# A change to a kernel

A Trainium2 kernel in Tile. Each change is traced through the code before it is run; then its result is given, and at the end why.

## The inputs

From the reference program:

~~~python
kernel_name = 'mk_xattn_seq_d2_seqx_r4_96f1b7'
~~~

The reference program's inputs, by name, type and shape:

~~~text
x: float32 [8, 256, 256]
ctx_1024: float32 [8, 256, 256]
L0_xattn_mmha_wq: float32 [256, 256]
L0_xattn_mmha_wq_b: float32 [256]
L0_xattn_mmha_wk: float32 [256, 256]
L0_xattn_mmha_wk_b: float32 [256]
L0_xattn_mmha_wv: float32 [256, 256]
L0_xattn_mmha_wv_b: float32 [256]
L0_xattn_mmha_wo: float32 [256, 256]
L0_xattn_mmha_wo_b: float32 [256]
L0_xattn_mha_wq: float32 [256, 256]
L0_xattn_mha_wq_b: float32 [256]
L0_xattn_mha_wk: float32 [256, 256]
L0_xattn_mha_wk_b: float32 [256]
L0_xattn_mha_wv: float32 [256, 256]
L0_xattn_mha_wv_b: float32 [256]
L0_xattn_mha_wo: float32 [256, 256]
L0_xattn_mha_wo_b: float32 [256]
L0_xattn_ln1_g: float32 [256]
L0_xattn_ln1_b: float32 [256]
L0_xattn_ln2_g: float32 [256]
L0_xattn_ln2_b: float32 [256]
L0_xattn_ln3_g: float32 [256]
L0_xattn_ln3_b: float32 [256]
L0_xattn_ffn_w1: float32 [256, 1024]
L0_xattn_ffn_b1: float32 [1024]
L0_xattn_ffn_w2: float32 [1024, 256]
L0_xattn_ffn_b2: float32 [256]
L1_xattn_sa_wq: float32 [256, 256]
L1_xattn_sa_bq: float32 [256]
L1_xattn_sa_wk: float32 [256, 256]
L1_xattn_sa_bk: float32 [256]
L1_xattn_sa_wv: float32 [256, 256]
L1_xattn_sa_bv: float32 [256]
L1_xattn_sa_wo: float32 [256, 256]
L1_xattn_sa_bo: float32 [256]
L1_xattn_ca_wq: float32 [256, 256]
L1_xattn_ca_bq: float32 [256]
L1_xattn_ca_wk: float32 [256, 256]
L1_xattn_ca_bk: float32 [256]
L1_xattn_ca_wv: float32 [256, 256]
L1_xattn_ca_bv: float32 [256]
L1_xattn_ca_wo: float32 [256, 256]
L1_xattn_ca_bo: float32 [256]
L1_xattn_ln1_g: float32 [256]
L1_xattn_ln1_b: float32 [256]
L1_xattn_ln2_g: float32 [256]
L1_xattn_ln2_b: float32 [256]
L1_xattn_ln3_g: float32 [256]
L1_xattn_ln3_b: float32 [256]
L1_xattn_router_w: float32 [256, 8]
L1_xattn_router_b: float32 [8]
L1_xattn_e_w1: float32 [8, 256, 1024]
L1_xattn_e_b1: float32 [8, 1024]
L1_xattn_e_w2: float32 [8, 1024, 256]
L1_xattn_e_b2: float32 [8, 256]
~~~

## The kernel

This version passes the check below. Parts that the changes do not touch are left out, as marked.

~~~python
from contextlib import ExitStack
import concourse.bass as bass
import concourse.tile as tile
from concourse import mybir
from concourse.bass import ts
from concourse.masks import make_causal_mask, make_identity
from concourse._compat import with_exitstack
FP = mybir.dt.float32
AF = mybir.ActivationFunctionType
ALU = mybir.AluOpType
AX = mybir.AxisListType
PSUM = bass.MemoryType.PSUM
P = 128
B, S, D = 8, 256, 256
H, DK = 16, 16
NT = S // P
NC = D // P
FF = 1024
NF = FF // P
NE = 8
TILES = B * NT
EPS = 1e-5
MASKED = -1e30
ISQ = 0.25
ATTN = [
# ... lines 26 to 30 left out
V_BQ, V_BK, V_BV = (0, 10, 12, 14), (2, 16, 18, 20), (8, 22, 24, 26)
V_LN, V_B1 = (4, 28, 32, 36, 40), 44
V_FIRST, V_ROWS = 10, 52
LNS = ["L0_xattn_ln1", "L0_xattn_ln2", "L0_xattn_ln3", "L1_xattn_ln1", "L1_xattn_ln2"]
SLOTS_OF = dict(
# ... lines 36 to 39 left out
CAP = B * S
SLOTS = 39 * P
MT = SLOTS // P
EARLY = 6
MA = min(15, -(-(EARLY * 2 * S - NE * (P - 1)) // P))
MB = MT - MA
ROW = D + 2 * NE
CLEAR = 12
EPS_US = 0.02
PAIR_US = 0.3
TURN_US = {"all": 0.1, "rows": 0.21, "columns": 0.145}
TABLE_US = 1.3
STEP = 0.28
class Value:
    def __init__(self, store, name, shape=None, dtype=FP):
        self.store, self.name, self.shape, self.dtype = store, name, shape, dtype
        self.writers, self.readers = [], []
        self.slot = self.tile = None
        self.left, self.free, self.at = 0, 0.0, 0.0
class Piece:
    __slots__ = "engine busy delay emit deps values half kind batch rank then waits ready done".split()
class Plan:
    def __init__(self, stores):
        self.stores = stores
        self.free = {k: [0.0] * n for k, (n, _) in stores.items()}
        self.pieces = []
        self.batch = 0
        self.under_way = None
    def put(self, value, slot, at):
        value.slot, value.free, value.at = slot, at, at
        self.free[value.store][slot] = None
        self.make(value)
        return value
    def make(self, v):
        if v.tile is None:
            v.tile = self.stores[v.store][1](v)
    def add(self, engine, busy, delay, emit, reads=(), writes=(), changes=(), half=None, deps=(), kind=None, rank=None):
        w = Piece()
        w.rank = rank
        w.engine, w.busy, w.delay, w.emit, w.half = engine, busy, delay, emit, half
        w.kind = kind or ("all" if half is None else "rows")
        need = list(deps)
        for v in reads:
            need += v.writers
        for v in changes:
            need += v.writers + v.readers
        for v in writes:
            need += v.readers
        for v in reads:
            v.readers.append(w)
        for v in (*writes, *changes):
            v.writers.append(w)
        w.values = list(dict.fromkeys([*reads, *writes, *changes]))
        if self.under_way is not None:
            w.values.append(self.under_way)
        for v in w.values:
            v.left += 1
        w.deps = list(dict.fromkeys(need))
        w.batch = self.batch
        w.then, w.waits, w.done = [], len(w.deps), None
        w.ready = max((v.at for v in w.values), default=0.0)
        for d in w.deps:
            d.then.append(w)
        self.pieces.append(w)
        return w
    def slots_at(self, pieces):
        need = {}
        for v in dict.fromkeys(v for w in pieces for v in w.values):
            if v.slot is None:
                need[v.store] = need.get(v.store, 0) + 1
        at = 0.0
        for store, n in need.items():
            free = sorted(x for x in self.free[store] if x is not None)
            if len(free) < n:
                return None
            at = max(at, free[n - 1])
        return at
# ... lines 117 to 134 left out
    def order(self):
        engines = dict.fromkeys(w.engine for w in self.pieces)
        of = {}
# ... lines 138 to 140 left out
        for b, pieces in of.items():
            for i, w in enumerate(pieces):
                w.rank = b * STEP + i / len(pieces)
        self.open = {e: [w for w in self.pieces if w.engine == e and not w.waits] for e in engines}
        idle = dict.fromkeys(engines, 0.0)
        kind = table = None
# ... lines 147 to 160 left out
            def partner(start, w):
                for at, o in sorted(can, key=lambda c: c[1].rank):
                    if o.half is not None and o.half != w.half and at <= start + PAIR_US:
                        both = self.slots_at([w, o])
                        if both is not None and both <= max(start, at) + 1e-9:
                            return max(start, at), o
                return None
            def rank(c):
                lone = e == "PE" and c[1].half is not None and partner(*c) is None
                return (lone, c[1].rank)
# ... lines 171 to 191 left out
    def issue(self):
        for group in self.order():
            for w in group:
                for v in w.values:
                    self.make(v)
            steps = [w.emit() for w in group]
            if group[0].half is not None:
                for parts in zip(*steps):
                    for part in parts:
                        for step in part:
                            step()
@with_exitstack
def decoder_layers(ctx: ExitStack, tc: tile.TileContext, a: dict, out: bass.AP):
    nc = tc.nc
    const = ctx.enter_context(tc.tile_pool(name="const", bufs=1))
    def ctile(name, shape):
        return const.tile(shape, FP, name=name, tag=name)
# ... lines 209 to 219 left out
    f1 = ctile("f1", [P, NC, FF])
    f2 = ctile("f2", [P, NF, D])
    vT = ctile("vT", [P, V_ROWS])
    eb2 = ctile("eb2", [NE, D])
    rw = ctile("rw", [P, NC, NE])
    rb = ctile("rb", [P, NE])
    b1v = ctile("b1v", [P, NF, NE])
    w1_rows = a["L1_xattn_e_w1"].rearrange("e (p c) f -> (e p) (c f)", c=NC)
    w2_rows = a["L1_xattn_e_w2"].rearrange("e (a p j) d -> (e a p) (j d)", p=P, j=2)
    def load_w1(w1, rows):
        nc.sync.dma_start(out=w1.rearrange("p c f -> p (c f)"), in_=w1_rows[rows, :])
    def load_w2(w2, rows):
        nc.sync.dma_start(
            out=w2.rearrange("p (a j) d -> p a (j d)", j=2),
            in_=w2_rows[rows, :].rearrange("(a p) x -> p a x", p=P),
        )
    scatters = []
    xs = tc.dram_tile([NE * CAP + P, ROW], FP, name="xs")
    ys = tc.dram_tile([SLOTS + 2 * B * S, D], FP, name="ys")
    def tb(name, *shape):
        return ctile(name, [P, *shape])
    def tt(o, x, y, op):
        nc.vector.tensor_tensor(o, x, y, op)
    def table_of(name, n):
        return tb("mine" + name, n, NE), const.tile(
            [P, n, 2], mybir.dt.int32, name="regs" + name, tag="regs" + name
        )
    mine_a, regs_a = table_of("_a", MA)
    mine_b, regs_b = table_of("_b", MB)
    taken = tb("taken", NE)
    t_after, t_more = tb("after", max(MA, MB), NE), tb("more", NE, CAP // P)
    t_cum, t_where = tb("cum", NE, NE), tb("where", max(MA, MB), 2)
    begin, end, tiles = tb("begin", NE), tb("end", NE), tb("tiles", NE)
    t_late, t_row, t_gap = (tb(n, max(MA, MB)) for n in ("late", "row", "gap"))
    def slot_table(tokens, early):
        n = MA if early else MB
        mine, regs = (mine_a, regs_a) if early else (mine_b, regs_b)
        after, where = t_after[:, 0:n, :], t_where[:, 0:n, :]
        late, row, gap = t_late[:, 0:n], t_row[:, 0:n], t_gap[:, 0:n]
        no = tile_no[:, 0:n, :]
        def over_n(t):
            return t.unsqueeze(1).to_broadcast([P, n, NE])
        def tiles_of():
            count = tokens().unsqueeze(2).to_broadcast([P, NE, CAP // P])
            tt(t_more, count, steps[1] if early else steps[0], ALU.is_ge if early else ALU.is_gt)
            nc.vector.tensor_reduce(tiles, t_more, AX.X, ALU.add)
            if not early:
                tt(tiles, tiles, taken, ALU.subtract)
            tt(t_cum, upto, tiles.unsqueeze(1).to_broadcast([P, NE, NE]), ALU.mult)
            nc.vector.tensor_reduce(end, t_cum, AX.X, ALU.add)
            tt(begin, end, tiles, ALU.subtract)
        def mine_of():
            tt(mine, no, over_n(begin), ALU.is_ge)
            tt(after, no, over_n(end), ALU.is_ge)
            if not early:
                nc.vector.tensor_scalar(late, no[:, :, 0], end[:, NE - 1 : NE], None, ALU.is_ge)
                nc.vector.memset(after[:, :, NE - 1 : NE], 0.0)
            tt(mine, mine, after, ALU.subtract)
        def where_of():
            tt(after, mine, over_n(e_row), ALU.mult)
            nc.vector.tensor_reduce(where[:, :, 0], after, AX.X, ALU.add)
            if early:
                nc.vector.tensor_scalar(end, end, float(MA), None, ALU.min)
                nc.vector.scalar_tensor_tensor(taken, begin, float(MA), end, ALU.min, ALU.subtract)
                nc.vector.tensor_scalar(taken, taken, -1.0, None, ALU.mult)
            else:
                tt(begin, begin, taken, ALU.subtract)
            nc.vector.scalar_tensor_tensor(begin, begin, -float(P), cap_row, ALU.mult, ALU.add)
            tt(after, mine, over_n(begin), ALU.mult)
        def regs_of():
            nc.vector.tensor_reduce(row, after, AX.X, ALU.add)
            to = where[:, :, 1] if early else row
            nc.vector.scalar_tensor_tensor(to, no[:, :, 0], float(P), row, ALU.mult, ALU.add)
            if not early:
                nc.vector.tensor_scalar(gap, row, -1.0, float(NE * CAP), ALU.mult, ALU.add)
                tt(gap, gap, late, ALU.mult)
                tt(where[:, :, 1], row, gap, ALU.add)
            nc.vector.tensor_copy(regs, where)
        return [(1.4, tiles_of), (1.2, mine_of), (1.4, where_of), (1.0, regs_of)]
    def row_begins(regs, i):
        return nc.sync.value_load(regs[0:1, i, 1:2], min_val=0, max_val=NE * CAP)
    def expert_row(regs, i):
        return nc.sync.value_load(regs[0:1, i, 0:1], min_val=0, max_val=(NE - 1) * P)
    def turn_rows(xp, xg):
        xgc = xg[:, 0:D].rearrange("s (p c) -> s c p", c=NC)
        for c in range(NC):
            nc.tensor.transpose(xp[:, c, :], xgc[:, c, :], ident)
    def biases_of(bsel, b1, mine):
        tt(bsel, b1v, mine.unsqueeze(1).to_broadcast([P, NF, NE]), ALU.mult)
        nc.vector.tensor_reduce(b1, bsel, AX.X, ALU.add)
    def rows_of(sel, gt, to, xg, mine, own):
        tt(
            sel,
            xg[:, D:].rearrange("p (k e) -> p k e", e=NE),
            mine.unsqueeze(1).to_broadcast([P, 2, NE]),
            ALU.mult,
        )
        nc.vector.tensor_reduce(gt, sel, AX.X, ALU.add)
        nc.vector.tensor_scalar(to, gt[:, 1:2], own, None, ALU.max)
    def hidden(hp, half, w1, xT):
        cols = w1.rearrange("p c (a q j) -> p c a j q", q=P, j=2)
        for fi in range(NF // 2):
            f = half * (NF // 2) + fi
            for c in range(NC):
                nc.tensor.matmul(
                    hp[:, fi, :],
                    lhsT=cols[:, c, f // 2, f % 2, :],
                    rhs=xT[:, c, :],
                    start=(c == 0),
                    stop=(c == NC - 1),
                )
    def gelu(h, hp, half, b1):
        for fi in range(NF // 2):
            f = half * (NF // 2) + fi
            nc.scalar.activation(h[:, f, :], hp[:, fi, :], AF.Gelu, bias=b1[:, f : f + 1])
    def outputs(yp, h, w2, part=range(NF)):
        for f in part:
            nc.tensor.matmul(yp, lhsT=h[:, f, :], rhs=w2[:, f, :], start=(f == 0), stop=(f == NF - 1))
    adds = []
    def add_rows(to, yo):
        ins = nc.gpsimd.indirect_dma_start(
            out=ys[:, :],
            out_offset=bass.IndirectOffsetOnAxis(ap=to, axis=0),
            in_=yo,
            in_offset=None,
            compute_op=ALU.add,
        )
        tc.declare_no_dep(ins.ins, group="outputs", reason="no two slots of tokens share a row")
        tc.add_to_no_dep_group("outputs", ins.ins)
        adds.append(ins.ins)
    def after_all(ins, writes, reason):
        for w in writes:
            tc.add_manual_dep(
                ins.ins,
                w.name,
                mybir.DependencyInfo(mybir.DependencyClass.Sync, mybir.DependencyReason.DATA),
                reason=reason,
            )
    def over_tiles(row, n):
        return row.unsqueeze(1).to_broadcast([P, n, D])
    with ExitStack() as st:
        wpool = st.enter_context(tc.tile_pool(name="wpool", bufs=1))
        stage = st.enter_context(tc.tile_pool(name="stage", bufs=1))
        work = st.enter_context(tc.tile_pool(name="work", bufs=1))
        psum = st.enter_context(tc.tile_pool(name="psum", bufs=1, space=PSUM))
        def wtile(name, shape):
            return wpool.tile(shape, FP, name=name, tag=name)
        def bank_tile(slot, shape, name):
            return psum.tile(shape, FP, name=name, tag=f"bank{slot}")
        def slot_tile(v):
            return work.tile(v.shape, v.dtype, name=v.name, tag=f"{v.store}{v.slot}")
        aw01 = wtile("aw01", [P, 2, 4, NC, D])
        f_sp = wtile("f_sp", [P, NF, S])
        flat = [aw01[:, i].rearrange("p k c d -> p (k c d)") for i in range(2)]
        ew1 = [f1, flat[0].rearrange("p (c f) -> p c f", c=NC)]
        ew2 = [f2, flat[1].rearrange("p (f d) -> p f d", f=NF)]
        eh = [f_sp[:, 4 * n : 4 * n + 4, :].rearrange("p a (b s) -> p (a b) s", s=P) for n in range(2)]
        m_sp = [wtile(f"m_sp{n}", [P, NT, P]) for n in range(SLOTS_OF["m"])]
        v_sp = [wtile(f"v_sp{n}", [P, NT, H, 32]) for n in range(SLOTS_OF["v"])]
        make = {k: slot_tile for k in SLOTS_OF}
        make["bank"] = lambda v: bank_tile(v.slot, v.shape, v.name)
        make["m"] = lambda v: m_sp[v.slot]
        make["v"] = lambda v: v_sp[v.slot]
# ... lines 383 to 388 left out
        KB_US = 240.0
        given = {}
        def load(name, kb, rank, emit, value=None, engine="SP", reads=()):
            if value is None:
                value = given[name] = Value("given", name)
            busy = kb / KB_US if engine == "SP" else 0.5
            plan.add(engine, busy, 2.0, emit, reads, [value], rank=rank)
            return value
        nc.gpsimd.memset(warm, 0.0)
        nc.scalar.copy(warm, warm)
        vrows = stage.tile([V_FIRST, P], FP, name="vrows", tag="vrows")
        vrows2 = stage.tile([V_ROWS - V_FIRST, P], FP, name="vrows2", tag="vrows2")
        def vector_rows(at, n, name):
            t, at = (vrows, at) if at < V_FIRST else (vrows2, at - V_FIRST)
            nc.scalar.dma_start(out=t[at : at + n, :], in_=a[name].rearrange("(c p) -> c p", p=P))
        def ln_vectors(i):
            vector_rows(V_LN[i], NC, LNS[i] + "_g")
            vector_rows(V_LN[i] + 2, NC, LNS[i] + "_b")
# ... lines 407 to 411 left out
        late_rows = [(lambda at=at, n=n, name=name: vector_rows(at, n, name)) for at, n, name in [
            *((V_BK[i], NC, ATTN[i][3]) for i in range(1, 4)),
            *((V_BQ[i], NC, ATTN[i][1]) for i in range(1, 4)),
            *((V_BV[i], NC, ATTN[i][5]) for i in range(1, 4)),
            *((V_LN[i] + 2 * n, NC, LNS[i] + ("_g", "_b")[n]) for i in range(1, len(LNS)) for n in range(2)),
            (V_B1, NF, "L0_xattn_ffn_b1"),
        ]]
        for row in late_rows:
            load("vectors", 0, 0.06, row, given.get("vectors"), "ACT", [given["first rows"]])
        rows32 = ident.rearrange("p (j r) -> p j r", r=32)
        qmask = wtile("qmask", [P, 2, 1])
# ... lines 423 to 430 left out
        def key_biases(i):
            for s in range(2):
                nc.vector.tensor_scalar(
                    kbias[:, s, i, :],
                    vT[:, V_BK[i] : V_BK[i] + NC],
                    kmask[:, s : s + 1],
                    one[:, s : s + 1],
                    ALU.mult,
                    ALU.add,
                )
# ... lines 441 to 443 left out
        def load_weights(i, k, rank):
            name = ATTN[i][dict(q=0, k=2, v=4, o=6)[k]]
            t = aw[i][k] = aw01[:, i, "kqvo".index(k)] if i < 2 else wtile(f"w{k}{i}", [P, NC, D])
            src = a[name].rearrange("(c p) d -> p c d", p=P)
            load(f"w{k}{i}", 256, rank, lambda: nc.sync.dma_start(out=t, in_=src))
        def load_row(pool, name, rank, given_as):
            t = pool.tile([P, D], FP, name="r_" + name, tag="r_" + name)
            src = a[name].partition_broadcast(P)
            load(given_as, 128, rank, lambda: nc.sync.dma_start(out=t, in_=src))
            return t
        def load_x(store, name, src, b, rank):
            v = Value(store, f"{name}_{b}", [P, NT, D])
            return load(None, 256, rank, lambda: nc.sync.dma_start(out=v.tile, in_=src[b]), v)
        def load_bias(i, rank):
            aw[i]["bo"] = load_row(wpool, ATTN[i][7], rank, f"bo{i}")
# ... lines 459 to 463 left out
        held = {0: [first_use["ew1", 1]], 1: [first_use["ew2", 1]], 2: [], 3: []}
# ... lines 465 to 477 left out
        for i in (1, 2, 3):
# ... lines 479 to 482 left out
            if i == 1:
                src = a["L0_xattn_ffn_w1"].rearrange("(c p) f -> p c f", p=P)
                load("f1", 1024, 0.45, lambda src=src: nc.sync.dma_start(out=f1, in_=src))
                src2 = a["L0_xattn_ffn_w2"].rearrange("(f p) d -> p f d", p=P)
                load("f2", 1024, 0.45, lambda src=src2: nc.sync.dma_start(out=f2, in_=src))
# ... lines 488 to 493 left out
        erows = stage.tile([4 * NE, 2 * P], FP, name="erows", tag="erows")
# ... lines 495 to 499 left out
        ):
            load("rows", 32, 0.8, lambda t=t, src=src: nc.sync.dma_start(out=t, in_=src), given.get("rows"))
        def fill(dst, row, needs):
            blocks = dst.rearrange("(n p) r -> p n r", p=P)
            n = blocks.shape[1]
# ... lines 505 to 530 left out
        def later(us, emit):
            plan.add("POOL", us, 0.1, emit, changes=[routing], rank=0.1)
        def numbers(name, shape, pattern, base=0, mult=0):
            t = const.tile(shape, FP, name=name, tag=name)
# ... lines 535 to 545 left out
        def count(name, shape, pattern):
            return numbers(name, [P, *shape], pattern)
# ... lines 548 to 553 left out
        before = ctile("before", [P, P])
# ... lines 555 to 566 left out
        empty = stage.tile([P, ROW], FP, name="empty", tag="empty")
# ... lines 568 to 581 left out
        hot_sum = [const.tile([P, NT + 1, NE], FP, name=f"hs{b}", tag=f"hs{b}") for b in range(B)]
        later(0.1, lambda: nc.gpsimd.memset(hot_sum[0][:, 0, :], 0.0))
        add = plan.add
        def bank(name, *shape):
            return Value("bank", name, [P, *shape])
        def pe(n, emit, reads, writes, columns=256, passes=2, **kw):
            busy = n * passes * columns / 256 * 0.2145
            return add("PE", busy, 0.25, emit, reads, writes, **kw)
        def dve(columns, emit, reads=(), writes=(), changes=(), **kw):
            return add("DVE", 0.07 + columns * 0.00104, 0.15, emit, reads, writes, changes, **kw)
        def act(columns, emit, reads=(), writes=(), changes=(), more=0.0, **kw):
            busy = 0.07 + more + columns * 0.00082
            return add("ACT", busy, 0.2, emit, reads, writes, changes, **kw)
        def pool(columns, emit, reads=(), writes=(), changes=(), **kw):
            busy = 0.1 + columns * 0.00228
            return add("POOL", busy, 0.1, emit, reads, writes, changes, **kw)
        def transposed(x, ln=None):
            ps, xT = bank("tps", NC, S), Value("hT", "hT", [P, NC, S])
            def turn():
                for t in range(NT):
                    for c in range(NC):
                        nc.tensor.transpose(
                            ps.tile[:, c, ts(t, P)], x.tile[:, t, ts(c, P)], ident
                        )
# ... lines 606 to 609 left out
            def scaled(c):
                g, b = V_LN[ln] + c, V_LN[ln] + 2 + c
                nc.scalar.activation(
                    xT.tile[:, c, :],
                    ps.tile[:, c, :],
                    AF.Identity,
                    bias=vT[:, b : b + 1],
                    scale=vT[:, g : g + 1],
                )
# ... lines 619 to 621 left out
        def matmuls(ps, pairs):
            for n, (lhsT, rhs) in enumerate(pairs):
                nc.tensor.matmul(ps, lhsT=lhsT, rhs=rhs, start=(n == 0), stop=(n == len(pairs) - 1))
        def attention(i, hT, kvT, xb, causal, y):
# ... lines 626 to 634 left out
                def keys(s):
                    nc.scalar.activation(
                        k[c].tile[:, s, :],
                        ps.tile,
                        AF.Identity,
                        bias=kbias[:, s, i, c : c + 1],
                        scale=kmask[:, s : s + 1],
                    )
# ... lines 643 to 679 left out
            def rows(j, s, n):
                return slice(32 * j, 32 * j + (32 if s else n))
            def steps(sc, lhsT, rhs, at):
                def step(s, n):
                    nc.tensor.matmul(
                        sc[n].tile[:, at(s), :], lhsT=lhsT(s, n), rhs=rhs(s, n), start=True, stop=True
                    )
                return [[lambda s=s, n=n: step(s, n) for n in range(2)] for s in range(2)]
# ... lines 688 to 692 left out
                        def lhsT(s, n, half=half, qc=qc):
                            return q[c].tile[rows(2 * half + n, s, DK), s, ts(qc, P)]
                        def rhs(s, n, half=half, keys=keys):
                            return k[c].tile[rows(2 * half + n, s, DK), s, 0:keys]
# ... lines 697 to 730 left out
            def subtract(c):
                ps = bank("m_ps", S)
                def turn():
                    for qc in range(NT):
                        nc.tensor.transpose(ps.tile[:, ts(qc, P)], m[c].tile[:, qc, :], ident)
                pe(2, turn, [m[c]], [ps], P, 1)
                def less():
                    for s in range(2):
                        t = q[c].tile[:, s, :]
                        nc.vector.scalar_tensor_tensor(
                            t, ps.tile, one[:, s : s + 1], t, ALU.mult, ALU.add
                        )
                dve(2 * S + 220, less, [ps], changes=[q[c]])
            def weights(c):
                p = Value("p", "p", [P, NT, 4, 2, S])
                for kc in range(NT):
                    q0 = P if causal and kc else 0
                    for half in range(2):
                        sc = [bank("sc", 2, S - q0) for _ in range(2)]
                        def lhsT(s, n, half=half, kc=kc):
                            return k[c].tile[rows(2 * half + n, s, DK + 1), s, ts(kc, P)]
                        def rhs(s, n, half=half, q0=q0):
                            return q[c].tile[rows(2 * half + n, s, DK + 1), s, q0:S]
                        pe(
                            4,
                            lambda sc=sc, lhsT=lhsT, rhs=rhs: steps(sc, lhsT, rhs, lambda s: s),
                            [q[c], k[c]],
                            [*sc, p],
                            (S - q0) / 2,
                            half=half,
                        )
                        def exp(n, half=half, kc=kc, q0=q0, sc=sc):
                            nc.scalar.activation(
                                p.tile[:, kc, 2 * half + n, :, q0:S], sc[n].tile, AF.Exp, scale=ISQ
                            )
                        for n in range(2):
                            act(2 * (S - q0), lambda n=n, exp=exp: exp(n), [sc[n]], [p], kind="exp")
                        def keep_causal(half=half, kc=kc, q0=q0):
                            t = p.tile[:, kc, 2 * half : 2 * half + 2, :, q0 : q0 + P]
                            t = t.rearrange("p j s q -> p (j s) q")
                            nc.gpsimd.affine_select(
                                out=t,
                                in_=t,
                                compare_op=ALU.is_ge,
                                fill=0.0,
                                base=0,
                                pattern=[[0, 4], [1, P]],
                                channel_multiplier=-1,
                            )
                        if causal:
                            pool(330, keep_causal, changes=[p])
                return p
            def product(c, p):
                ps, osum = bank("o_ps", 2, S), Value("osum", "osum", [P, 2, S])
                def product():
                    for s in range(2):
                        for kc in range(NT):
                            q0 = P if causal and kc else 0
                            for j in range(4):
                                nc.tensor.matmul(
                                    ps.tile[32 * j : 32 * j + 32, s, q0:S],
                                    lhsT=v.tile[:, kc, 8 * c + 2 * j + s, :],
                                    rhs=p.tile[:, kc, j, s, q0:S],
                                    start=(kc == 0),
                                    stop=(kc == NT - 1),
                                )
# ... lines 797 to 802 left out
                def turn():
                    for qc in range(NT):
                        for s in range(2):
                            nc.tensor.transpose(
                                ps.tile[:, qc, s, :], osum.tile[:, s, ts(qc, P)], ident
                            )
                pe(4, turn, [osum], [ps], P, 1)
                def divide():
                    t = ps.tile.rearrange("p t s (j r) -> p (t s j) r", r=32)
                    nc.vector.reciprocal(r.tile, t[:, :, DK : DK + 1])
                    for qc in range(NT):
                        nc.vector.tensor_tensor(
                            o.tile[:, qc, :].rearrange("p (j s d) -> p s j d", s=2, d=DK),
                            ps.tile[:, qc].rearrange("p s (j r) -> p s j r", r=32)[:, :, :, 0:DK],
                            r.tile[:, 8 * qc : 8 * qc + 8, :]
                            .rearrange("p (s j) x -> p s j x", s=2)
                            .to_broadcast([P, 2, 4, DK]),
                            ALU.mult,
                        )
                dve(S + 300, divide, [ps], [o, r])
                back = bank("oT_ps", S)
                def turn_back():
                    for t in range(NT):
                        nc.tensor.transpose(back.tile[:, ts(t, P)], o.tile[:, t, :], ident)
# ... lines 827 to 861 left out
        def turned_vectors(name, rows, at, layers):
            n = rows.shape[0]
            ps, turned = Value("bank", "vps", [P, n]), Value("given", name)
            pe(1, lambda: nc.tensor.transpose(ps.tile, rows, ident[:n, :n]), [given[name]], [ps], P, 1)
            dve(20, lambda: nc.vector.tensor_copy(vT[:, at : at + n], ps.tile), [ps], [turned])
            given[name] = turned
            for i in layers:
                dve(150, lambda i=i: key_biases(i), [turned], [given.setdefault(f"kb{i}", Value("given", f"kb{i}"))])
        def expert_biases():
            ps = bank("eps", 2, 4 * NE)
            def turn():
                for j in range(2):
                    nc.tensor.transpose(
                        ps.tile[:, j, :],
                        erows.rearrange("r (p j) -> r j p", j=2)[:, j, :],
                        ident[: 4 * NE, : 4 * NE],
                    )
            pe(1, turn, [given["rows"]], [ps], P, 1)
            def copy():
                for j in range(2):
                    nc.vector.tensor_copy(
                        b1v.rearrange("p (a j) e -> p j e a", j=2)[:, j],
                        ps.tile[:, j, :].rearrange("p (e a) -> p e a", a=4),
                    )
# ... lines 886 to 892 left out
            def widen():
                at = V_BV[i]
                row = vT[:, at : at + NC].unsqueeze(2)
                nc.vector.tensor_copy(wide.tile, row.to_broadcast([P, NC, P]))
# ... lines 897 to 916 left out
        def new_x(name):
            return Value("x", name, [P, NT, D])
        def plus_row(x, row, deps=(), row_is=None):
            xb = Value("xb", "xb", [P, NT, D])
            pool(
                NT * D,
                lambda: nc.gpsimd.tensor_tensor(xb.tile, x.tile, over_tiles(row, NT), ALU.add),
                [x, given[row_is]] if row_is else [x],
                [xb],
                deps=deps,
            )
            return xb
# ... lines 929 to 949 left out
            def stats(t):
                nc.vector.bn_stats(st.tile[:, t, 0:6], x.tile[:, t, :])
                nc.vector.bn_aggr(st.tile[:, t, 6:8], st.tile[:, t, 0:6])
            def apply(t):
                nc.vector.tensor_scalar(
                    hn.tile[:, t, :],
                    x.tile[:, t, :],
                    st.tile[:, t, 6:7],
                    st.tile[:, t, 8:9],
                    ALU.subtract,
                    ALU.mult,
                )
# ... lines 962 to 981 left out
            def relu(n, ps):
                at = V_B1 + n
                bias = vT[:, at : at + 1]
                if n % 2:
                    nc.vector.tensor_scalar(f.tile[:, n, :], ps.tile, bias, 0.0, ALU.add, ALU.max)
                else:
                    nc.scalar.activation(f.tile[:, n, :], ps.tile, AF.Relu, bias=bias)
# ... lines 989 to 1019 left out
        def route(b, xT, rows):
            logits = bank("lg_ps", NT, NE)
            def score():
                for t in range(NT):
                    matmuls(
                        logits.tile[:, t, :],
                        [(xT.tile[:, c, ts(t, P)], rw[:, c, :]) for c in range(NC)],
                    )
# ... lines 1028 to 1030 left out
            def field(name):
                if name in names:
                    return rt.tile[:, :, NE * names.index(name) : NE * names.index(name) + NE]
                if name in ("hot", "picked"):
                    at = 5 * NE + (name == "picked") * 2 * NE
                    return rt.tile[:, :, at : at + 2 * NE].rearrange("p t (k e) -> p t k e", e=NE)
                at = 9 * NE + ["top", "m0", "m1", "at", "", "g", ""].index(name)
                n = 2 if name in ("at", "g") else 1
                return rt.tile[:, :, at : at + n]
            def wide(t):
                return t.to_broadcast([P, NT, NE])
            def over(t):
                return t.unsqueeze(1).to_broadcast([P, NT, NE])
            def tt(o, x, y, op):
                return dve(
                    16, lambda: nc.vector.tensor_tensor(o(), x(), y(), op), changes=[rt]
                )
            def F(name):
                return lambda: field(name)
            def W(name):
                return lambda: wide(field(name))
            def reduce(o, x, op):
                dve(
                    16, lambda: nc.vector.tensor_reduce(field(o), x(), AX.X, op), changes=[rt]
                )
            def hot(n):
                return lambda: field("hot")[:, :, n, :]
# ... lines 1058 to 1064 left out
            tt(F("pw"), F("pw"), W("top"), ALU.subtract)
            act(16, lambda: nc.scalar.activation(field("pw"), field("pw"), AF.Exp), changes=[rt], kind="exp")
            reduce("top", F("pw"), ALU.add)
            dve(16, lambda: nc.vector.reciprocal(field("top"), field("top")), changes=[rt])
            tt(F("pw"), F("pw"), W("top"), ALU.mult)
            def pick(p, n):
                m = f"m{n}"
                reduce(m, F(p), ALU.max)
                tt(F("key"), F(p), W(m), ALU.is_equal)
                tt(F("key"), F("key"), lambda: over(rev), ALU.mult)
                reduce("top", F("key"), ALU.max)
                tt(hot(n), F("key"), W("top"), ALU.is_equal)
# ... lines 1077 to 1104 left out
            def count():
                matmuls(rank.tile, [(before, field("both")), (ones, hs[:, 0:NT, :])])
# ... lines 1107 to 1109 left out
                lambda: nc.vector.tensor_tensor(field("slot"), rank.tile, over(first_slot), ALU.add),
# ... lines 1111 to 1119 left out
            reduce("at", F("picked"), ALU.add)
            to = Value("to", "to", [P, NT, 2], mybir.dt.uint32)
            dve(16, lambda: nc.vector.tensor_copy(to.tile, field("at")), [rt], [to])
            def g(n):
                return lambda: field("g")[:, :, n : n + 1]
            tt(g(1), F("m1"), F("m0"), ALU.subtract)
            act(16, lambda: nc.scalar.activation(g(1)(), g(1)(), AF.Exp), changes=[rt], kind="exp")
            dve(
                16,
# ... lines 1129 to 1161 left out
            def scatter(t, n):
                ins = nc.gpsimd.indirect_dma_start(
                    out=xs[:, :],
                    out_offset=bass.IndirectOffsetOnAxis(ap=to.tile[:, t, n : n + 1], axis=0),
                    in_=rows.tile[:, t, :],
                    in_offset=None,
                )
                tc.declare_no_dep(ins.ins, group="rows", reason="no two tokens share a slot")
                tc.add_to_no_dep_group("rows", ins.ins)
                scatters.append(ins.ins)
                nc.gpsimd.memset(between, 0.0)
            for t in range(NT):
                for n in range(2):
                    add("POOL", 1.0, 2.0, lambda t=t, n=n: scatter(t, n), [rows, to], kind="scatter")
            cps = Value("bank", "cT_ps", [NE, NT, P])
            combT = Value("combT", "combT", [NE, NT, P])
            def turn():
                for t in range(NT):
                    nc.tensor.transpose(cps.tile[:, t, :], comb()[:, t, :], ident)
            pe(2, turn, [rows], [cps], P, 1)
            dve(2 * P, lambda: nc.vector.tensor_copy(combT.tile, cps.tile), [cps], [combT])
            ps = bank("b2_ps", NT, D)
            def biases():
                for t in range(NT):
                    matmuls(ps.tile[:, t, :], [(combT.tile[:, t, :], eb2)])
            pe(2, biases, [combT], [ps])
            y = Value("y", "y", [P, NT, D])
            dve(
                NT * D,
                lambda: nc.vector.tensor_tensor(y.tile, ps.tile, rows.tile[:, :, 0:D], ALU.add),
                [ps, rows],
                [y],
            )
            to_y = ys[SLOTS + b * S : SLOTS + (b + 1) * S, :].rearrange("(t p) d -> p t d", p=P)
            add("SP", 0.1, 3.0, lambda: nc.sync.dma_start(out=to_y, in_=y.tile), [y], kind="x rows")
            return row_done
        turned_vectors("first rows", vrows, 0, [0])
        routed = []
        table = {}
        def count_tiles(b, last, early):
            ps = bank("n_ps", NE)
            hs = hot_sum[b][:, NT, :]
            pe(
                1,
                lambda: nc.tensor.matmul(ps.tile, lhsT=ones, rhs=hs, start=True, stop=True),
                [given["routing"]],
                [ps],
                16,
                deps=routed,
            )
            last = [last, *table.values()]
            for us, part in slot_table(lambda: ps.tile, early):
                last = [add("DVE", us, 0.1, part, [ps], deps=last)]
            table[early] = last[0]
        def early_tile(i):
            rank = 10.0 + i
            xg, xT = Value("xin", "e_xg", [P, ROW]), Value("cin", "e_xT", [P, NC, P])
            w1, w2, h = Value("ew1", "e_w1"), Value("ew2", "e_w2"), Value("eh", "e_h")
            sm, to = Value("es", "e_small", [P, 90]), Value("to", "e_to", [P, 1], mybir.dt.uint32)
            yo = Value("y", "e_yo", [P, D])
            needs = [table[True]]
            def load_rows():
                ins = nc.sync.dma_start(out=xg.tile, in_=xs[bass.ds(row_begins(regs_a, i), P), :])
                if i == 0:
                    after_all(ins, scatters, "rows of the early batches")
            add("SP", 3.5, 2.0, lambda: load_w1(w1.tile, bass.ds(expert_row(regs_a, i), P)), [], [w1], deps=needs, rank=rank)
            add("SP", 0.8, 2.0, load_rows, [], [xg], deps=[*needs, *early_scatters, *early_loads], rank=rank)
            add(
                "SP",
                3.5,
                2.0,
                lambda: load_w2(w2.tile, bass.ds(expert_row(regs_a, i) * 4, 4 * P)),
                [],
                [w2],
                deps=needs,
                rank=rank,
# ... lines 1238 to 1242 left out
            def field(a, *shape):
                n = 1
                for k in shape:
                    n *= k
                t = sm.tile[:, a : a + n]
                return t.rearrange("p (a b) -> p a b", b=shape[-1]) if len(shape) > 1 else t
            b1 = lambda: field(64, NF)
            gt = lambda: field(88, 2)
            mine = mine_a[:, i, :]
            dve(200, lambda: biases_of(field(0, NF, NE), b1(), mine), [given["b1v"]], [sm], deps=needs, rank=rank)
            dve(
                200,
                lambda: rows_of(field(72, 2, NE), gt(), to.tile, xg.tile, mine, own_row[:, i : i + 1]),
                [xg],
                [to],
                changes=[sm],
                rank=rank,
            )
            hp = [bank("e_hp", NF // 2, P) for _ in range(2)]
            for half in range(2):
                pe(
                    8,
                    lambda half=half: hidden(hp[half].tile, half, w1.tile, xT.tile),
                    [w1, xT],
                    [hp[half]],
                    140,
                    rank=rank,
                )
            for half in range(2):
                add(
# ... lines 1273 to 1277 left out
                    [h],
                    kind="gelu",
                    rank=rank,
                )
            yp = bank("e_yp", D)
            for half in range(2):
                part = range(half * NF // 2, (half + 1) * NF // 2)
                pe(
                    NF // 2,
                    lambda part=part: outputs(yp.tile, h.tile, w2.tile, part),
                    [h, w2],
                    [yp] if half == 0 else [],
                    changes=[yp] if half else [],
                    rank=rank,
                )
            dve(
                D,
                lambda: nc.vector.tensor_scalar(yo.tile, yp.tile, gt()[:, 0:1], None, ALU.mult),
                [yp, sm],
                [yo],
                rank=-1.0,
            )
            def add_out():
                add_rows(to.tile, yo.tile)
                nc.gpsimd.memset(between, 0.0)
            add("POOL", 1.6, 4.0, add_out, [yo, to], deps=[w for w in plan.pieces if w.kind == "x rows" and w.batch < EARLY], rank=rank)
        early_loads = []
        for b in range(B):
# ... lines 1306 to 1314 left out
                    def turn(cin=cin, cps=cps):
                        for t in range(NT):
                            for c in range(NC):
                                nc.tensor.transpose(
                                    cps.tile[:, c, ts(t, P)], cin.tile[:, t, ts(c, P)], ident
                                )
# ... lines 1321 to 1331 left out
            x = new_x("x4")
            attention(2, hT, hT, xb, True, x)
            hn = normal(x)
            xb = Value("xb", "xb", [P, NT, D])
            gain_and_bias(hn, xb, 1, deps=folded(3))
            hT = transposed(hn, 3)
            x = new_x("x6")
            attention(3, hT, cT, xb, False, x)
            hn = normal(x)
            rows = Value("rows", "rows", [P, NT, ROW])
            gain_and_bias(hn, rows, 2, slice(0, D))
            last = route(b, transposed(hn, 4), rows)
            done = last
            if b == 0:
                expert_biases()
            if b == EARLY - 1:
                early_scatters = [w for w in plan.pieces if w.kind == "scatter"]
                count_tiles(b, last, True)
            if b == B - 1:
                count_tiles(b, last, False)
        plan.under_way = None
        for i in range(MA):
            early_tile(i)
        with tc.manual_schedule():
            plan.issue()
    small = ctx.enter_context(tc.tile_pool(name="small", bufs=10))
    slots = ctx.enter_context(tc.tile_pool(name="slots", bufs=4))
    moe_w = ctx.enter_context(tc.tile_pool(name="moe_w", bufs=4))
    fin = ctx.enter_context(tc.tile_pool(name="fin", bufs=2))
    with ExitStack() as st:
        ps_x = st.enter_context(tc.tile_pool(name="ps_x", bufs=2, space=PSUM))
        ps_h = st.enter_context(tc.tile_pool(name="ps_h", bufs=4, space=PSUM))
        ps_y = st.enter_context(tc.tile_pool(name="ps_y", bufs=2, space=PSUM))
        def fetch(i):
            er = expert_row(regs_b, i)
            w1 = moe_w.tile([P, NC, FF], FP, name="w1", tag="w1")
            load_w1(w1, bass.ds(er, P))
            sr = row_begins(regs_b, i)
            xg = slots.tile([P, ROW], FP, name="xg", tag="xg")
            ins = nc.sync.dma_start(out=xg, in_=xs[bass.ds(sr, P), :])
            if i == 0:
                after_all(ins, scatters, "rows of all tokens")
            w2 = moe_w.tile([P, NF, D], FP, name="w2", tag="w2")
            load_w2(w2, bass.ds(er * 4, 4 * P))
            xp = ps_x.tile([P, NC, P], FP, name="xp", tag="x")
            turn_rows(xp, xg)
            xT = slots.tile([P, NC, P], FP, name="xT", tag="xT")
            nc.vector.tensor_copy(xT, xp)
            bsel = small.tile([P, NF, NE], FP, name="bsel", tag="bsel")
            b1 = small.tile([P, NF], FP, name="b1", tag="b1")
            biases_of(bsel, b1, mine_b[:, i, :])
            sel = small.tile([P, 2, NE], FP, name="sel", tag="sel")
            gt = small.tile([P, 2], FP, name="gt", tag="gt")
            to = small.tile([P, 1], mybir.dt.uint32, name="to_y", tag="to_y")
            rows_of(sel, gt, to, xg, mine_b[:, i, :], own_row[:, i : i + 1])
            return w1, w2, xT, b1, gt, to
        def first(t):
            w1, w2, xT, b1, gt, to = t
            h = slots.tile([P, NF, P], FP, name="h", tag="h")
            for half in range(2):
                hp = ps_h.tile([P, NF // 2, P], FP, name="hp", tag="h")
                hidden(hp, half, w1, xT)
                gelu(h, hp, half, b1)
            return h
        def second(t, h):
            w1, w2, xT, b1, gt, to = t
            yp = ps_y.tile([P, D], FP, name="yp", tag="y")
            outputs(yp, h, w2)
            yo = small.tile([P, D], FP, name="yo", tag="yo")
            nc.vector.tensor_scalar(yo, yp, gt[:, 0:1], None, ALU.mult)
            add_rows(to, yo)
        with tc.manual_schedule(engines={mybir.EngineType.PE}):
            ahead = [fetch(0)]
            last = None
            for i in range(MB):
                t = ahead.pop(0)
                h = first(t)
                for n in (1, 2):
                    if i + n < MB and len(ahead) < n:
                        ahead.append(fetch(i + n))
                if last is not None:
                    second(*last)
                last = (t, h)
            second(*last)
    QT, NQ = 4, TILES // 4
    HT = QT // 2
    def rows_by_four(t):
        return t.rearrange("(q p t) d -> q p t d", p=P, t=QT)
    ys_rows = [rows_by_four(ys[SLOTS + n * B * S : SLOTS + (n + 1) * B * S, :]) for n in range(2)]
    out_by_four = rows_by_four(out_rows)
    def fin_tiles(name, *shape):
        return [fin.tile([P, QT, *shape], FP, name=name, tag=name, bufs=NQ) for _ in range(NQ)]
    ps_f = ctx.enter_context(tc.tile_pool(name="ps_f", bufs=2 * NQ, space=PSUM))
    y, y2, o = fin_tiles("y_fin", D), fin_tiles("y2_fin", D), fin_tiles("o_fin", D)
    st, mv, rs = fin_tiles("f_st", 6), fin_tiles("f_mv", 2), fin_tiles("f_rs", 2)
    halves = [slice(0, HT), slice(HT, QT)]
    sums = {}
    def both(q):
        for n in range(2):
            ps = sums[q, n] = ps_f.tile([P, HT, D], FP, name="both", tag="both")
            for t in range(HT):
                pairs = [(ident, x[q][:, HT * n + t, :]) for x in (y, y2)]
                for k, (lhsT, rhs) in enumerate(pairs):
                    nc.tensor.matmul(ps[:, t, :], lhsT=lhsT, rhs=rhs, start=(k == 0), stop=(k == 1))
    def row(q, t):
        return sums[q, t // HT][:, t % HT, :]
    def stats(q, tiles):
        for t in tiles:
            nc.vector.bn_stats(st[q][:, t, :], row(q, t))
    def measure(q):
        for t in range(QT):
            nc.vector.bn_aggr(mv[q][:, t, :], st[q][:, t, :])
        nc.vector.tensor_scalar(rs[q][:, :, 0], mv[q][:, :, 1], EPS, None, ALU.add)
        nc.gpsimd.tensor_tensor(rs[q][:, :, 0], rs[q][:, :, 0], nhalf4, ALU.pow)
    def normal_of(q):
        nc.vector.scalar_tensor_tensor(
            rs[q][:, :, 1], mv[q][:, :, 0], -1.0, rs[q][:, :, 0], ALU.mult, ALU.mult
        )
        for t in range(QT):
            nc.scalar.activation(
                o[q][:, t, :],
                row(q, t),
                AF.Identity,
                bias=rs[q][:, t, 1:2],
                scale=rs[q][:, t, 0:1],
            )
    def gain(q, part):
        t = o[q][:, part, :]
        to = out_by_four[q][:, part, :]
        tt(t, t, over_tiles(ln_rows[3, "g"], HT), ALU.mult)
        if q < last:
            nc.gpsimd.dma_start(out=to, in_=t, accum_op=ALU.add)
        else:
            tt(t, t, over_tiles(ln_rows[3, "b"], HT), ALU.add)
            nc.sync.dma_start(out=to, in_=t)
    for q in range(NQ):
        for queue, t, src in ((nc.sync, y, ys_rows[0]), (nc.scalar, y2, ys_rows[1])):
            for n, part in enumerate(halves if q == 0 else [slice(0, QT)]):
                ins = queue.dma_start(out=t[q][:, part, :], in_=src[q][:, part, :])
                if q == 0 and n == 0:
                    after_all(ins, adds, "rows of all experts")
    last = NQ - 1
    with tc.manual_schedule():
        for q in range(NQ):
            both(q)
# ... lines 1477 to 1487 left out
def kernel(**inputs):
# ... lines 1489 to 1493 left out
    for name, value in inputs.items():
        v = _np.ascontiguousarray(value)
        arrays[f"in_{name}"] = v
        args[name] = nc.dram_tensor(
            f"in_{name}", v.shape, mybir.dt.from_np(v.dtype), kind="ExternalInput"
        ).ap()
    out = nc.dram_tensor("out_0", (B, S, D), FP, kind="ExternalOutput").ap()
    with tile.TileContext(nc) as tc:
        decoder_layers(tc, args, out)
    r = _run(nc, [arrays], core_ids=[0])
    return r.results[0]["out_0"]
~~~

## The check

Each version is built for the chip and then run in the instruction-level simulator with its race detector on. The run must end, and the outputs must be finite and agree with the reference within bounds. A version can fail by a data race, a semaphore race, a deadlock, NaN or inf, wrong values, a read of memory that it has not written, or a refusal by the build. The simulator fills memory that was never written with NaN and refuses most reads of bytes that still belong to an earlier tile. Tile gives a tile its slot at its first write; tiles of one tag take their slots in the order in which the code first writes them, while other ready work may be reordered; a deadlock over slots is found when the kernel is built.

## Change 1, to the kernel above

~~~diff
--- before.py
+++ after.py
@@ -335,8 +335,8 @@
     def outputs(yp, h, w2, part=range(NF)):
         for f in part:
             nc.tensor.matmul(yp, lhsT=h[:, f, :], rhs=w2[:, f, :], start=(f == 0), stop=(f == NF - 1))
-    adds = []
-    def add_rows(to, yo):
+    adds, late_rows_of_x = [], []
+    def add_rows(to, yo, behind=()):
         ins = nc.gpsimd.indirect_dma_start(
             out=ys[:, :],
             out_offset=bass.IndirectOffsetOnAxis(ap=to, axis=0),
@@ -346,6 +346,7 @@
         )
         tc.declare_no_dep(ins.ins, group="outputs", reason="no two slots of tokens share a row")
         tc.add_to_no_dep_group("outputs", ins.ins)
+        after_all(ins, behind, "the rows of x that are added to")
         adds.append(ins.ins)
     def after_all(ins, writes, reason):
         for w in writes:
@@ -1193,7 +1194,13 @@
                 [y],
             )
             to_y = ys[SLOTS + b * S : SLOTS + (b + 1) * S, :].rearrange("(t p) d -> p t d", p=P)
-            add("SP", 0.1, 3.0, lambda: nc.sync.dma_start(out=to_y, in_=y.tile), [y], kind="x rows")
+            def x_rows():
+                ins = nc.sync.dma_start(out=to_y, in_=y.tile)
+                if b >= EARLY:
+                    tc.declare_no_dep(ins.ins, group="outputs", reason="no early tile has a row of these")
+                    tc.add_to_no_dep_group("outputs", ins.ins)
+                    late_rows_of_x.append(ins.ins)
+            add("SP", 0.1, 3.0, x_rows, [y], kind="x rows")
             return row_done
         turned_vectors("first rows", vrows, 0, [0])
         routed = []
@@ -1362,17 +1369,20 @@
         ps_x = st.enter_context(tc.tile_pool(name="ps_x", bufs=2, space=PSUM))
         ps_h = st.enter_context(tc.tile_pool(name="ps_h", bufs=4, space=PSUM))
         ps_y = st.enter_context(tc.tile_pool(name="ps_y", bufs=2, space=PSUM))
-        def fetch(i):
+        def weights(i):
             er = expert_row(regs_b, i)
             w1 = moe_w.tile([P, NC, FF], FP, name="w1", tag="w1")
             load_w1(w1, bass.ds(er, P))
+            w2 = moe_w.tile([P, NF, D], FP, name="w2", tag="w2")
+            load_w2(w2, bass.ds(er * 4, 4 * P))
+            return w1, w2
+        def fetch(i):
+            w1, w2 = loaded.pop(0)
             sr = row_begins(regs_b, i)
             xg = slots.tile([P, ROW], FP, name="xg", tag="xg")
             ins = nc.sync.dma_start(out=xg, in_=xs[bass.ds(sr, P), :])
             if i == 0:
                 after_all(ins, scatters, "rows of all tokens")
-            w2 = moe_w.tile([P, NF, D], FP, name="w2", tag="w2")
-            load_w2(w2, bass.ds(er * 4, 4 * P))
             xp = ps_x.tile([P, NC, P], FP, name="xp", tag="x")
             turn_rows(xp, xg)
             xT = slots.tile([P, NC, P], FP, name="xT", tag="xT")
@@ -1399,18 +1409,23 @@
             outputs(yp, h, w2)
             yo = small.tile([P, D], FP, name="yo", tag="yo")
             nc.vector.tensor_scalar(yo, yp, gt[:, 0:1], None, ALU.mult)
-            add_rows(to, yo)
-        with tc.manual_schedule(engines={mybir.EngineType.PE}):
+            add_rows(to, yo, late_rows_of_x)
+        with tc.manual_schedule(engines={mybir.EngineType.PE, mybir.EngineType.SP}):
+            loaded = [weights(0), weights(1)]
             ahead = [fetch(0)]
             last = None
             for i in range(MB):
                 t = ahead.pop(0)
                 h = first(t)
-                for n in (1, 2):
-                    if i + n < MB and len(ahead) < n:
+                for n in (1, 2) if i == 0 else (2,):
+                    if i + n < MB:
+                        if i == 0:
+                            loaded.append(weights(n + 1))
                         ahead.append(fetch(i + n))
                 if last is not None:
                     second(*last)
+                    if i + 3 < MB:
+                        loaded.append(weights(i + 3))
                 last = (t, h)
             second(*last)
     QT, NQ = 4, TILES // 4
~~~

### Trace

1. Hunks in order.
 - `adds, late_rows_of_x = [], []`: a new list. `add_rows(to, yo, behind=())` has a new parameter, and each add gets manual Sync edges from `behind`; it touches the DRAM tensor `ys`.
 - `x_rows()` replaces a lambda. For `b >= EARLY` the SP store of `y.tile` into `ys` joins the no-dependency group "outputs" and is recorded.
 - `fetch` is split: `weights(i)` loads w1 and w2 (pool `moe_w`, bufs 4 per tag), and `fetch` pops a pair from `loaded`.
 - The late loop: SP is also put under `manual_schedule`, `add_rows` gets `late_rows_of_x`, and the order of weight loads is new.

2. Constants. `MT = 39`. `EARLY * 2 * S` = 3072 and `NE * (P - 1)` = 1016; the difference 2056 over 128 rounds up to 17, so `MA = 15` and `MB = 24`. `ys` has 39*128 = 4992 slot rows, then two halves of 2048 token rows.

3. Names. `add_rows` calls `after_all`, which is defined below it in the same function, but the first call comes at `plan.issue()`, after both definitions. `b` and `to_y` in `x_rows` are locals of one call of `route(b, xT, rows)`, so each closure has its own. `loaded` is assigned before `fetch(0)` pops from it. The new outer `weights(i)` does not collide with `weights(c)`, which is local to `attention`. `for n in (1, 2) if i == 0 else (2,)` parses as a conditional iterable. Names are in order.

4. When is `late_rows_of_x` filled? `x_rows` runs as an `emit` inside `plan.issue()`, which ends before the late pools are opened. Batches 6 and 7 each append one store, so the list holds two instructions when `second` first passes it. An early add passes `behind=()`, which gives an empty loop.

5. May an early add touch a row of batches 6 or 7? The stores write `ys[SLOTS + b * S : SLOTS + (b + 1) * S, :]`: for b = 6 rows 6528 to 6783, for b = 7 rows 6784 to 7039. Early tiles are counted from `hot_sum[b][:, NT, :]` at b = 5, with `steps[1]` and `ALU.is_ge`, meaning full tiles only. At least (3072 - 1016)/128, so 17 whole tiles exist, and 15 are taken. Every slot of such a tile belongs to a token of batches 0 to 5, provided slots go in running order per expert, as `(ones, hs[:, 0:NT, :])` added to `before` suggests. Some filling lines are left out. Target rows in the first half are then at most 4992 + 1535 = 6527. Row 6527 against 6528: disjoint.

6. What of the early batches' rows? For b = 0 to 5 the store stays outside the group, so ordinary tracking against the adds remains, and `deps=[w for w in plan.pieces if w.kind == "x rows" and w.batch < EARLY]` still puts those pieces first, since `kind="x rows"` is kept. The first add waits for those stores, and later adds sit behind it on the Pool queue, whose waits hold back later issue.

7. Late tiles can hold tokens of any batch, so their adds read and write rows 6528 to 7039. Automatic edges from the two stores are now given up. What replaces them? `after_all(ins, behind, ...)` draws a Sync edge with reason DATA from both stores to each of the 24 adds. The open question is whether a manual edge between two members of one group is kept. `declare_no_dep` drops what tracking would infer; the edge is explicit and is recorded afterwards through `add_manual_dep`. The Trainium skill's DMA page warns that an accumulate reads its destination and writes it later, with nothing holding the bytes, and that only the earlier DMA's full semaphore helps. A Sync edge is that wait. No printed line cancels it.

8. The final reads. The first load on each of SP and ACT takes `after_all(ins, adds, ...)`. Each late add waits for both late stores, so a load that waits for all adds comes after the stores too. The loads are not in the group, so tracking of reads against writers also stands. Ordering holds through the adds.

9. The SBUF side of `x_rows`. `y.tile` and `yo.tile` share store "y". The store and the add both only read their tiles; the next writer of a slot is a DVE instruction outside the group, and it waits on the slot's release. An edge between a store and an add is not needed there.

10. Run the late loop's lists.
 - Before: `loaded = [0, 1]`; `fetch(0)` pops 0.
 - i = 0: `first(0)`; load 2, `fetch(1)` pops 1; load 3, `fetch(2)` pops 2; `loaded = [3]`, `ahead = [1, 2]`. `last` is None.
 - i = 1: pops tile 1; `fetch(3)` pops 3; `second(0)`; load 4.
 - i = 12: pops tile 12; `fetch(14)` pops 14, loaded at i = 11; `second(11)`; load 15.
 - i = 20: `fetch(22)`, `second(19)`, load 23.
 - i = 21: `fetch(23)` pops 23; 24 is not below `MB`, so no load.
 - i = 22 and 23: no fetch; `second(21)`, `second(22)`, then the final `second(23)`.
 The old condition also fetched 1 and 2 at i = 0 and `i + 2` afterwards. Pairs match tiles throughout; no pop finds an empty list.

11. Deadlock with SP fixed? SP order: w0, w1, xg0, w2, xg1, w3, xg2, xg3, w4, xg4, w5, xg5. PE order: turn 0, hidden 0, turn 1, turn 2, hidden 1, turn 3, outputs 0, hidden 2, turn 4, outputs 1, hidden 3.
 Four weight slots hold 0 to 3, so w4 needs hidden 0 and outputs 0. Before outputs 0 on PE stands turn 3, which needs xg3; SP issues xg3 before w4. Next, w5 needs outputs 1, behind turn 4, which needs xg4, which SP issues before w5. In general w(i+3) waits for outputs i-1, whose latest PE predecessor from SP is xg(i+2), issued just before. At the end w23 waits for outputs 19, behind turn 22; xg22 precedes w23. No cycle there.

12. Other slots. xg4 needs tile 0's transposes and `rows_of(0)` on DVE, neither of which needs SP again. xT and h have 4 slots and at most about three or four tiles live: xT4 needs hidden 0, already past. `ps_x` has 2: turn 2 needs the DVE copy of tile 0. `ps_h` has 4 against two per tile; gelu frees them. `small` has 10: `to` of tile 10 waits for add 0, which follows outputs 0. The adds' new wait is on stores issued in the earlier plan, which do not depend on the late loop.

13. The moved reads. `weights` issues `expert_row(regs_b, i)` on SP, reading `regs_b`, written by `nc.vector.tensor_copy(regs, where)` in the table of batch 7 and tracked. w0 and w1 come from input tensors, so going ahead of the scatter wait is harmless. xg0 still carries `after_all(ins, scatters, ...)`, and the other xg loads now come behind it on SP by fixed order. The w2 load follows w1 in one call with one register value. Operands and tile sizes are unchanged, so no space sum arises.

14. Early adds and late stores now run without mutual order on one tensor, and `out=ys[:, :]` names it whole. If races are judged by the rows touched, step 5 separates them; if by declared groups, both belong to "outputs", as the adds among themselves do. Clearing of `ys` lies in lines left out and no finding is rested on it.

15. Weighing. No fault was followed to a failure. The riskiest new access is a late add onto rows of batches 6 and 7, closed by `after_all(ins, behind, "the rows of x that are added to")`; the early side is closed by the full-tile count. What remains is how a manual edge inside a group is handled, which would show as a race. The forecast is that the version passes.

Verdict before the run: it passes the check (chance of passing: 77 in 100).

### Result

The version passed the check. It also gave the right result on a Trainium2 chip.

## Why change 1 passed

A near version deadlocked:

~~~text
DeadlockException: Deadlock detected!
Tile w2_12070 (needed by I-12071, InstDMACopy from kernel.py::232) is waiting for a slot of tag 'w2' (without tag= or offset=, a tile's tag is its name) of pool 'moe_w' (bufs=4); all of that tag's slots are held by w2_11886, w2_11899, w2_11965, w2_12004.
Tile b1_12809 (needed by I-12811, InstTensorReduce from kernel.py::309) is waiting for a slot of tag 'b1' (without tag= or offset=, a tile's tag is its name) of pool 'small' (bufs=10); all of that tag's slots are held by b1_12023, b1_12089, b1_12169, b1_12249, b1_12329, b1_12409, b1_12489, b1_12569, b1_12649, b1_12729.
[cut]
~~~

From that version to this one:

~~~diff
--- before.py
+++ after.py
@@ -1378,7 +1378,5 @@
             return w1, w2
         def fetch(i):
-            w1, w2 = loaded.pop()
-            if i + 1 < MB:
-                loaded.append(weights(i + 1))
+            w1, w2 = loaded.pop(0)
             sr = row_begins(regs_b, i)
             xg = slots.tile([P, ROW], FP, name="xg", tag="xg")
@@ -1414,5 +1412,5 @@
             add_rows(to, yo, late_rows_of_x)
         with tc.manual_schedule(engines={mybir.EngineType.PE, mybir.EngineType.SP}):
-            loaded = [weights(0)]
+            loaded = [weights(0), weights(1)]
             ahead = [fetch(0)]
             last = None
@@ -1420,9 +1418,13 @@
                 t = ahead.pop(0)
                 h = first(t)
-                for n in (1, 2):
-                    if i + n < MB and len(ahead) < n:
+                for n in (1, 2) if i == 0 else (2,):
+                    if i + n < MB:
+                        if i == 0:
+                            loaded.append(weights(n + 1))
                         ahead.append(fetch(i + n))
                 if last is not None:
                     second(*last)
+                    if i + 3 < MB:
+                        loaded.append(weights(i + 3))
                 last = (t, h)
             second(*last)
~~~

The change could most easily have broken at the SP order, now fixed by `manual_schedule`, against the four `w2` slots of `moe_w`. Tile 4's `w2` reuses tile 0's slot, so its load waits for `outputs` of tile 0. On PE that stands behind tile 3's transposes, which need `xg` of tile 3.

In this version trip i = 1 runs `ahead.append(fetch(i + n))`, then `second(*last)`, and only then `loaded.append(weights(i + 3))`. SP therefore issues `xg` 3 before weights 4, and nothing waits in a circle.

The near version called `loaded.append(weights(i + 1))` inside `fetch`, ahead of the row load. `fetch(3)` put weights 4 before `xg` 3, so `w2` 4 waited for `outputs` 0, which waited for turn 3, which waited for `xg` 3, queued behind `w2` 4. The message agrees: `w2_12070` waits while four earlier `w2` tiles hold every slot; that these are tiles 0 to 3 is likely, by order. The `b1` line is likely a consequence: DVE, not on manual order, ran ahead until its ten slots were full.

The deciding rule, that a load waiting for a slot must not precede on SP what frees it, comes from the code and the message.

The trace in hindsight. Step 11 decided it: its SP and PE orders recount correctly, with `xg` 3 before weights 4, and at the end `xg` 22 before weights 23. Step 10's lists also recount: no pop meets an empty list, and `MB` is 24.

Step 5 rests partly on left-out lines for the order of slots within an expert. Step 7 left open whether a manual edge between two members of "outputs" is kept. The race detector's clean run is consistent with that, and the chip's right result shows no harm in the run made; neither isolates the edge.

To carry over. When a change fixes an engine's order and moves loads ahead, write out that queue beside the queue that frees the slots, and check that the first load to reuse a slot comes after every load which the freeing instruction's predecessors need.
